# A change to a kernel

A Trainium2 kernel in raw Bass. Each change is traced through the code before it is run; then its result is given, and at the end why.

## The inputs

From the reference program:

~~~python
kernel_name = 'mk_macaron_d1_jaxref_r4_628b62'
_drawn_inputs = setup_inputs
def setup_inputs(seed: int=0):
    np.random.seed(seed)
    _w = jnp.asarray
    def _L0_attn_setup():
        import jax, jax.numpy as jnp
        import numpy as np
        N_HEAD = 16
        EPS = 1e-05
        ROPE_BASE = 10000.0
        key = jax.random.key(seed)
        ks = jax.random.split(key, 6)
        B, T, C = (2, 512, 256)
        s = 0.02
        return {'x': jax.random.normal(ks[0], (B, T, C), dtype=jnp.float32), 'wq': jax.random.normal(ks[1], (C, C), dtype=jnp.float32) * s, 'wk': jax.random.normal(ks[2], (C, C), dtype=jnp.float32) * s, 'wv': jax.random.normal(ks[3], (C, C), dtype=jnp.float32) * s, 'wproj': jax.random.normal(ks[4], (C, C), dtype=jnp.float32) * s, 'g_rms': jnp.ones((C // N_HEAD,), dtype=jnp.float32)}
    _L0_attn_in = _L0_attn_setup()
    def _L0_ffn_setup():
        import jax, jax.numpy as jnp
        import numpy as np
        D_MODEL = 256
        EXPERT_DIM = 1024
        N_EXPERTS = 8
        CAP_FACTOR = 0.5
        key = jax.random.key(seed)
        ks = jax.random.split(key, 7)
        inp = {'input': jax.random.normal(ks[0], (4, 1024, D_MODEL), dtype=jnp.float32), 'w_switch': jax.random.normal(ks[1], (D_MODEL, N_EXPERTS), dtype=jnp.float32) * 0.02, 'b_switch': jnp.zeros((N_EXPERTS,), jnp.float32), 'w1': jax.random.normal(ks[2], (N_EXPERTS, D_MODEL, EXPERT_DIM), dtype=jnp.float32) * 0.02, 'b1': jnp.zeros((N_EXPERTS, EXPERT_DIM), jnp.float32), 'w2': jax.random.normal(ks[3], (N_EXPERTS, EXPERT_DIM, D_MODEL), dtype=jnp.float32) * 0.02, 'b2': jnp.zeros((N_EXPERTS, D_MODEL), jnp.float32)}
        return inp
    _L0_ffn_in = _L0_ffn_setup()
    _d = {'L0_attn_x': _L0_attn_in['x'], 'L0_attn_wq': _L0_attn_in['wq'], 'L0_attn_wk': _L0_attn_in['wk'], 'L0_attn_wv': _L0_attn_in['wv'], 'L0_attn_wproj': _L0_attn_in['wproj'], 'L0_attn_g_rms': _L0_attn_in['g_rms'], 'L0_ffn_w_switch': _L0_ffn_in['w_switch'], 'L0_ffn_b_switch': _L0_ffn_in['b_switch'], 'L0_ffn_w1': _L0_ffn_in['w1'], 'L0_ffn_b1': _L0_ffn_in['b1'], 'L0_ffn_w2': _L0_ffn_in['w2'], 'L0_ffn_b2': _L0_ffn_in['b2']}
    _x0 = _d['L0_attn_x']
    _d['L0_attn_x'] = jax.random.normal(jax.random.fold_in(jax.random.key(seed), 1), (8, 1024, 256), dtype=_x0.dtype)
    del _x0
    return _d
def setup_inputs(seed=0):
    import zlib
    import numpy as np
    out = dict(_drawn_inputs(seed))
    spreads = {'L0_attn_g_rms': (1.0, 0.6),
     'L0_ffn_b_switch': (0.0, 0.1),
     'L0_ffn_b1': (0.0, 0.1),
     'L0_ffn_b2': (0.0, 0.1)}
    factors = {'L0_attn_wq': 4.119, 'L0_attn_wk': 4.151, 'L0_attn_wv': 2.873}
    for name, (base, spread) in spreads.items():
        noise = np.random.default_rng([zlib.crc32(name.encode()), seed]).standard_normal(out[name].shape)
        drawn = base * np.exp(spread * noise) if base else spread * noise
        out[name] = jnp.asarray(drawn.astype(out[name].dtype))
    for name, factor in factors.items():
        out[name] = (out[name] * factor).astype(out[name].dtype)
    return out
~~~

## The kernel

This version passes the check below. Parts that the changes do not touch are left out, as marked.

~~~python
import numpy as np
import concourse.bass as bass
from concourse import mybir
from collections import namedtuple
from contextlib import ExitStack
F32 = mybir.dt.float32
F32R = mybir.dt.float32r
BF16 = mybir.dt.bfloat16
I32 = mybir.dt.int32
ALU = mybir.AluOpType
ACT = mybir.ActivationFunctionType
AX = mybir.AxisListType
D = 256
H = 16
HD = 16
SEQ = 1024
NE = 8
HID = 1024
EPS = 1e-5
PIECE_Q = (0, 0, 1)
PIECE_K = (0, 1, 0)
ROWS_S, ROWS_ST = 49, 51
ROW, SENT = 516, 260
XC, SCC, TKC, MUC, RSC = 256, 512, 513, 514, 515
RELU_DVE = (3, 6)
UNIT = 16
BATCH = 64
LAG = 20
LATE = 2
HEADS, HEADS_ALONE = (1, 3, 0, 2), (0, 1, 2, 3)
RECIP = 21
EARLY = 12
XT_AT = (9, 10, 11, 12)
QK_AT = (16, 18, 20, 22, 24, 26, 28, 30)
ROOT_AT = (24, 32)
VALUES_AT = (52, 54, 56, 57)
PIECES = ((29, 0, 0), (31, 0, 1), (37, 0, 2), (39, 0, 3), (41, 1, 0), (43, 1, 1), (45, 1, 2), (47, 1, 3))
PIECES_0 = ((40, 0, 0), (41, 0, 2), (42, 1, 0), (43, 1, 2), (0, 1, 1), (1, 1, 3), (2, 0, 1), (4, 0, 3))
BEGIN = {1: 4, 2: 55, **{b: BATCH * (b - 1) - EARLY for b in range(3, 8)}}
PROJ_AT = (32, 33, 34, 35, 36, 37, 38, 39)
Way = namedtuple("Way", "stats mean inverse bias normal transposes turned logits logits_out back shift exp softmax "
                        "onehot count counted slots own settle scatter")
FIRST = (
# ... lines 44 to 76 left out
FIRST_END = 242
LEAVE = 43
LATER = Way(stats=[LEAVE - 8 + i for i in range(8)], mean=LEAVE, inverse=LEAVE, bias=LEAVE,
            normal=[LEAVE + 1 + i for i in range(4)], transposes=[LEAVE + t for t in (3, 4, 6, 8)],
            turned=[LEAVE + t for t in (3, 4, 6, 8)], logits=LEAVE + 10, logits_out=LEAVE + 10, back=LEAVE + 11,
            shift=LEAVE + 12, exp=LEAVE + 13, softmax=LEAVE + 14, onehot=LEAVE + 16, count=LEAVE + 19,
            counted=LEAVE + 19, slots=LEAVE + 20, own=LEAVE + 18,
            settle=[LEAVE + 23 + i for i in range(4)], scatter=[LEAVE + 27 + i for i in range(8)])
LAST = LEAVE + 35
AGAIN = (1, 48, 30, 2, 22, 6, 9)
AGAIN_AT = {17: 7, 18: 7, 19: 7, 20: 5}
RING = (4, 5, 6)
V_BANK = 7
RING_ALONE = (4, 5, 6, 1, 2, 3)
PRE, POST = 6, 7
class Own:
    def __init__(self, sem):
        self.sem, self.n = sem, 0
    def out(self, inst):
        inst.then_inc(self.sem, 1)
        self.n += 1
    def wait(self, e):
        e.wait_ge(self.sem, self.n)
class Side:
    def __init__(self):
        self.live = []
    def begin(self, base, gen):
        at = next(gen, None)
        if at is not None:
            self.live.append([base, base + at, gen])
    def run(self, n):
        for s in self.live:
            while s[1] is not None and s[1] <= n:
                at = next(s[2], None)
                s[1] = None if at is None else s[0] + at
        self.live = [s for s in self.live if s[1] is not None]
def way_of(c, NB):
    return LATER if c >= NB else FIRST[c]
def values_at(b, g):
    return VALUES_AT[g] - (4 if b == 2 else 0) if b else BATCH - 5 + g
def pieces(b, first=0, count=8):
    table = PIECES if b else PIECES_0
    for k in range(first, first + count):
        at, hf, j = table[k]
        yield k, at, hf, j, sum(p[1] == hf for p in table[:k])
def prepare(side, n, b, pre_x, split, values=None):
    side.begin(n, pre_x(b))
    side.begin(n, split(b) if b else split(b, 0, 4))
    if values is not None:
        for g in range(4):
            side.begin(n, values(b, g))
def build_program(nc, NB, x_in, wqkv, wproj, gq, wsw, bsw, w1, b1, w2, b2, cst, out):
    T = NB * SEQ
    NT = T // 128
    CAP = T // (2 * NE)
    CT = CAP // 128
    SLOTS = NE * CAP
    NU = NB * 4
    NS = NU * UNIT
    buf_d = [nc.dram_tensor(f"buf{i}", (SLOTS, SENT), F32, kind="Internal").ap() for i in range(2)]
    x2_d = nc.dram_tensor("x2d", (T, D), F32, kind="Internal").ap()
    after_d = [x2_d, out]
    rs_d = [nc.dram_tensor(f"rs{i}", (4, SEQ), F32, kind="Internal").ap() for i in range(2)]
    qs_d = [nc.dram_tensor(f"qs{i}", (2, 2 * D, SEQ), F32, kind="Internal").ap() for i in range(2)]
    ctx = ExitStack()
    with ctx:
        def sb(name, shape, dt=F32):
            return ctx.enter_context(nc.sbuf_tensor(name, shape, dt))
        def sem(name):
            return ctx.enter_context(nc.semaphore(name))
        def sems(name, n):
            return [sem(f"{name}{i}") for i in range(n)]
        QX = sb("QX", [128, 8, ROW])
        XTH = sb("XTH", [128, 2, SEQ], F32R)
# ... lines 151 to 153 left out
        XTP = nc.alloc_sbuf_tensor_at("XTP", [128, 2, SEQ], F32, offset=xt_at)
        XTL = nc.alloc_sbuf_tensor_at("XTL", [128, 2, SEQ], F32R, offset=xt_at)
        LT = sb("LT", [128, 256])
        CST = sb("CST", [128, 256 + NT + 64 + 64 + 128])
        CC = CST[:, 0:128].rearrange("p (t d) -> p t d", t=8)
        SS_ = CST[:, 128:256].rearrange("p (t d) -> p t d", t=8)
        TOK = CST[:, 256:256 + NT]
        o = 256 + NT
        DESC = CST[:, o:o + 64].rearrange("p (t e) -> p t e", e=8)
        ECAP = CST[:, o + 64:o + 128].rearrange("p (t e) -> p t e", e=8)
        IDN = CST[:, o + 128:o + 256]
        TRI = sb("TRI", [128, 128], BF16)
        ONES = sb("ONES", [128, 128], BF16)
        NEGH = sb("NEGH", [128, 32])
        GQ = sb("GQ", [128, 2, 16])
        TA = sb("TA", [128, 8, 2, 16])
        TB = sb("TB", [128, 8, 2, 16])
        WQH = sb("WQH", [128, 2, 768], F32R)
# ... lines 172 to 174 left out
        WQKV = nc.alloc_sbuf_tensor_at("WQKV", [128, 2, 768], F32, offset=wq_at)
        WQL = nc.alloc_sbuf_tensor_at("WQL", [128, 2, 768], F32R, offset=wq_at)
        WP = sb("WP", [128, 2, D])
        WSW = sb("WSW", [128, 2, 32])
        BSW = sb("BSW", [128, NE])
        B1 = sb("B1", [128, NE, 8])
        ST6 = sb("ST6", [128, 3, 8, 6])
        MV = sb("MV", [128, 3, 8, 2])
        VE = sb("VE", [128, 3, 8])
        SM = [sb(f"SM{i}", [128, 11, 64]) for i in range(2)]
        OHB = sb("OHB", [128, 3, 8, 8], BF16)
        CB = sb("CB", [128, 8], BF16)
        CF = sb("CF", [128, 2, 8])
        IDX = sb("IDX", [128, 2, NT], I32)
        NMX = sb("NMX", [128, 2, 32])
        MT = sb("MT", [32, 2, 2, 128], F32R)
        MR = sb("MR", [32, 2, 128])
        RS = sb("RS", [128, 3, 8])
        NB_ = sb("NB", [128, 3, 8])
        AB = sb("AB", [128, 2, 2, 8])
        RQ = sb("RQ", [128, 2, 128])
        RY = sb("RY", [128, 2, 128])
        RT = sb("RT", [128, 2, 128])
        RC = sb("RC", [128, 2, 32])
# ... lines 199 to 203 left out
        def put(name, shape, dt=F32, here=None):
            off = at[0] if here is None else here
            n = int(np.prod(shape[1:])) * (2 if dt == BF16 else 4) // 4
            if here is None:
                at[0] += n
            assert off + n <= words, (name, off, n)
            return nc.alloc_sbuf_tensor_at(name, shape, dt, offset=arena_at + 4 * off)
        def put2(name, shape):
            here = at[0]
            return put(name, shape), put(name + "R", shape, F32R, here=here)
        QK = put("QK", [128, 3, 512])
        T3 = put("T3", [128, 512])
        SQ = put("SQ", [128, 512])
        qr_at = at[0]
        QR = put("QR", [128, 8, 512])
        PX = put("PX", [128, 8, 256], here=qr_at + 2048)
        HI = put("HI", [128, 2, 512], F32R)
        R1, LO = put2("R1", [128, 2, 512])
        V17 = [put(f"V17{i}", [128, 8, H, 17]) for i in range(2)]
        QF = [put(f"QF{i}", [128, 2048], F32R) for i in range(3)]
        KF = [put(f"KF{i}", [128, 2048], F32R) for i in range(3)]
        PB = [put(f"PB{i}", [128, 2048]) for i in range(3)]
        YU = put("YU", [128, 2, 512])
        YT = put("YT", [128, 2, 1024])
        SB = put("SB", [128, 1024])
# ... lines 229 to 233 left out
        ZW = 4 * SENT
        ZT = put("ZT", [128, ZW])
        TRIF = put("TRIF", [128, 128])
        ONESF = put("ONESF", [128, 128])
        nx_at = at[0]
        HL, HLR = put2("HL", [128, 8, CAP])
        HHR = put("HHR", [128, 8, CAP], F32R)
        BL, BLR = put2("BL", [128, 2, CAP])
        BHR = put("BHR", [128, 2, CAP], F32R)
        BUF = [put(f"BUF{i}", [128, CT, SENT]) for i in range(3)]
        XB = put("XB", [128, CT, D])
        YO = [put(f"YO{i}", [128, CT, D]) for i in range(2)]
        B2 = put("B2", [128, NE, D])
        SIX = put("SIX", [128, NE, CT], I32)
        at[0] = nx_at
        xbuf = [QX] + [put(f"NX{i}", [128, 8, ROW]) for i in range(4)]
        SM += [put("SM2", [128, 11, 64])]
        XTP2 = put("XTP2", [128, 2, SEQ])
        PS = ctx.enter_context(nc.psum_tensor("PS", [128, 8, 512], F32))
        ld_cst, ld_par, ld_gq, ld_big, ld_b2 = sem("ld_cst"), sem("ld_par"), sem("ld_gq"), sem("ld_big"), sem("ld_b2")
        ld_tri = sem("ld_tri")
        ld_x, ld_px, ld_qx = sems("ld_x", NB), sem("ld_px"), sem("ld_qx")
        ld_w, ld_buf = sems("ld_w", 2), sems("ld_buf", 3)
        zeroed = sems("zeroed", 2)
        scat, st_x, st_o, st_y = sems("scat", 8), sems("st_x", NB), sems("st_o", 4), sems("st_y", 2)
        st_q, ld_u, ld_m = sems("st_q", 2), sems("ld_u", 3), sems("ld_m", 3)
        set_z, set_up, set_act = sem("set_z"), sem("set_up"), sem("set_act")
        ln_dev, ln_x0 = sem("ln_dev"), sem("ln_x0")
        ln_ve, ln_rs, ln_xn = sem("ln_ve"), sem("ln_rs"), sem("ln_xn")
        pn_ve, pn_rs, pn_xn = sem("pn_ve"), sem("pn_rs"), sem("pn_xn")
        xtq_full, xtq_out, lg_full, lg_out = sem("xtq_full"), sem("xtq_out"), sem("lg_full"), sem("lg_out")
        lt_full, lt_out, set_w = sem("lt_full"), sem("lt_out"), sem("set_w")
        rt_sub, rt_exp, rt_oh, rt_cb, rt_idx = sem("rt_sub"), sem("rt_exp"), sem("rt_oh"), sem("rt_cb"), sem("rt_idx")
        rt_sc, rt_ab = sem("rt_sc"), sem("rt_ab")
        cum_full, cum_out, settled = sem("cum_full"), sem("cum_out"), sem("settled")
        xb_done, bt_full, bt_out, bt_hi, bt_lo = sem("xb_done"), sem("bt_full"), sem("bt_out"), sem("bt_hi"), sem("bt_lo")
        w1_hi, w1_lo, w2_hi, w2_lo = sem("w1_hi"), sem("w1_lo"), sem("w2_hi"), sem("w2_lo")
        l1_full, h_act, h_dve, h_hi, h_lo = sem("l1_full"), sem("h_act"), sem("h_dve"), sem("h_hi"), sem("h_lo")
        l2_full, yo_sum, yo_done = sem("l2_full"), sem("yo_sum"), sem("yo_done")
        xt_full, xt_raw, xt_lo, v_full, v_out = sem("xt_full"), sem("xt_raw"), sem("xt_lo"), sem("v_full"), sem("v_out")
        qk_full, qk_out, qk_sq, sq_sum, rq_root, rope_free, rope_out = (
            sem("qk_full"), sem("qk_out"), sem("qk_sq"), sem("sq_sum"), sem("rq_root"), sem("rope_free"), sems("rope_out", 2))
        sp_full, sp_raw, sp_lo = sem("sp_full"), sem("sp_raw"), sems("sp_lo", 2)
        s_full, s_max, e_full, e_out, pv_full, pv_out = (
            sem("s_full"), sem("s_max"), sem("e_full"), sem("e_out"), sem("pv_full"), sem("pv_out"))
        mt_full, mt_hi, mt_out = sem("mt_full"), sem("mt_hi"), sem("mt_out")
        wq_hi, wq_lo = sem("wq_hi"), sem("wq_lo")
        ld_y, ld_rc, y_rec, st_rc, ld_sb, y_mul = (
            sem("ld_y"), sem("ld_rc"), sem("y_rec"), sems("st_rc", 2), sem("ld_sb"), sem("y_mul"))
        pj_full, pj_out, res_out = sem("pj_full"), sem("pj_out"), sem("res_out")
        own_v, own_a = Own(sem("own_v")), Own(sem("own_a"))
        own_g = Own(sem("own_g"))
        place = {}
        def xtq_bank(c, g):
            return g if c < NB else place["xtq", 4 * c + g]
        def lg_bank(c):
            return 4 + c % 2 if c < NB else place["lg", c]
        def lt_bank(c):
            return 7 if c < NB else place["lt", c]
        def cum_bank(c):
            return 6 if c < NB else place["cum", c]
        def xtq(c, g):
            return (XTP2 if c < NB and c % 2 else XTP)[:, :, g * 256:(g + 1) * 256]
        def heads(j):
            return HEADS if j < NS - LAG else HEADS_ALONE
        def batch_x(c):
            return xbuf[c % 5] if c < NB else QX
        def h_evicted(X, c8):
            n = sum(i in RELU_DVE for i in range(c8 + 1))
            if c8 in RELU_DVE:
                return h_dve, len(RELU_DVE) * X + n
            return h_act, (8 - len(RELU_DVE)) * X + c8 + 1 - n
        def rows(dram, b):
            return dram[b * SEQ:(b + 1) * SEQ, :].rearrange("(t p) d -> p t d", p=128)
        zw = SLOTS * SENT // 128 // ZW
        def sync_program(e):
            def zero(i, z):
                e.dma_start(buf_d[i].rearrange("(p z r) d -> z p (r d)", p=128, z=zw)[z], ZT[:, :]).then_inc(zeroed[i], 16)
            def load_w(X):
                k, x = X % 2, X % NE
                if X >= 2:
                    e.wait_ge(l2_full, 4 * (X - 1))
                e.dma_start(W1[k][:, :, :], w1[x].rearrange("(c p) n -> p c n", p=128)).then_inc(ld_w[k], 16)
                e.dma_start(W2[k][:, :, :], w2[x].rearrange("(k p) n -> p k n", p=128)).then_inc(ld_w[k], 16)
            def load_buf(X):
                ph, x = divmod(X, NE)
                if x >= 3:
                    e.wait_ge(yo_done, 4 * (X - 2))
                e.dma_start(BUF[x % 3][:, :, :],
                            buf_d[ph][x * CAP:(x + 1) * CAP, :].rearrange("(c p) d -> p c d", p=128)
                            ).then_inc(ld_buf[x % 3], 16)
            def experts(ph):
                for i in range(8):
                    e.wait_ge(scat[i], 16 * NB * (ph + 1))
                if ph:
                    e.wait_ge(pv_out, 2 * NU)
                    e.wait_ge(pj_full, 8 * NB)
                for x in range(3):
                    load_buf(NE * ph + x)
                e.dma_start(B2[:, :, :], b2.partition_broadcast(128)).then_inc(ld_b2, 16)
                for x in range(NE):
                    X = NE * ph + x
                    if x + 2 < NE:
                        load_w(X + 2)
                    if x + 3 < NE:
                        load_buf(X + 3)
                    if ph == 0:
                        for z in range(x * zw // NE, (x + 1) * zw // NE):
                            zero(1, z)
            def store_x(c):
                e.wait_ge(settled, 8 * c + 8)
                e.dma_start(rows(after_d[c // NB], c % NB), batch_x(c)[:, :, 0:D]).then_inc(st_x[c] if c < NB else st_o[c % 4], 16)
            def load_px(b):
                if b:
                    e.wait_ge(sp_full, 8 * b if b > 1 else 6)
                e.dma_start(PX[:, :, :], rows(x2_d, b)).then_inc(ld_px, 16)
            def stores(b, first=0, count=8):
                for k, at, hf, j, m in pieces(b, first, count):
                    yield at + 3
                    e.wait_ge(sp_lo[hf], 4 * b + m + 1)
                    if b >= 2 and k == 0:
                        for u in range(4 * b - 8, 4 * b - 4):
                            e.wait_ge(ld_u[u % 3], 192 * (u // 3 + 1))
                    for pc, src in enumerate((HI, LO)):
                        e.dma_start(qs_d[b % 2][pc, j * 128:(j + 1) * 128, hf * 512:(hf + 1) * 512],
                                    src[:, k % 2, :].bitcast(F32)).then_inc(st_q[k % 2], 16)
# ... lines 360 to 376 left out
            def load_max(u):
                e.wait_ge(mt_out, u + 1)
                for pc in range(2):
                    for ab in range(2):
                        row = 64 * ab + ROWS_S + pc
                        e.dma_start(QF[u % 3][row:row + 1, :].bitcast(F32).rearrange("q (a n) -> q a n", n=128),
                                    MT[16 * ab:16 * ab + 16, u % 2, pc, :].bitcast(F32)).then_inc(ld_m[u % 3], 16)
# ... lines 384 to 399 left out
            def spread(u):
                q, half = divmod(u, 2)
                e.wait_ge(y_rec, u + 1)
                e.dma_start(rs_d[u % 2].rearrange("h (i x) -> (h i) x", x=32), RC[:, u % 2, :]).then_inc(st_rc[u % 2], 16)
                yield LAG + LATE + RECIP + 2
                e.wait_ge(st_rc[u % 2], 16 * (u // 2 + 1))
                if half == 0 and q:
                    e.wait_ge(y_mul, 2 * q)
                for h in range(4):
                    row = 64 * half + 16 * h
                    e.dma_start(SB[row:row + 16, :], rs_d[u % 2][h:h + 1, :].to_broadcast([16, SEQ])).then_inc(ld_sb, 16)
            def load_qx(b):
                if b:
                    e.wait_ge(st_o[(b - 1) % 4], 16 * ((b - 1) // 4 + 1))
                    for i in range(8):
                        e.wait_ge(scat[i], 16 * (NB + b))
                e.dma_start(QX[:, :, XC:XC + D], rows(x2_d, b)).then_inc(ld_qx, 16)
            def unit(u):
                if u + 1 < NU and u % 4 < 3:
                    yield 5
                    load_unit(u + 1)
                yield 18
                load_max(u)
                yield LAG + LATE + 16
                gather(u)
                yield LAG + LATE + RECIP + 1
                yield from spread(u)
            def before(b):
                yield -3
                load_px(b)
                yield from stores(b) if b else stores(b, 0, 4)
                if b == 0:
                    load_unit(0)
                else:
                    yield BATCH * (b - 1) + (52 if b > 1 else 57) - BEGIN[b]
                    load_unit(4 * b)
            def after(b):
                yield 16
                load_qx(b)
                yield LEAVE + 28
                store_x(NB + b)
            def load_x(c):
                e.dma_start(batch_x(c)[:, :, XC:XC + D], rows(x_in, c)).then_inc(ld_x[c], 16)
# ... lines 443 to 510 left out
        def tensor_program(e):
            busy = {}
            def take(bank):
                if bank in busy:
                    e.wait_ge(*busy[bank])
            def transposes(bank, blocks):
                for j, block in enumerate(blocks):
                    m = e.transpose(PS[:, bank, j * 128:(j + 1) * 128], block, IDN)
                return m
            ringed, banks = [0], list(RING)
            def ring(kind, i):
                bank = place[kind, i] = banks[ringed[0] % len(banks)]
                ringed[0] += 1
                return bank
# ... lines 525 to 537 left out
            def route(c):
# ... lines 539 to 572 left out
                m.then_inc(cum_full, 1)
                busy[bank] = (cum_out, c + 1)
            def experts(ph):
                def gathered(X):
                    for g in range(0, CT, 2):
                        bank = PRE + g // 2
                        e.wait_ge(xb_done, 4 * X + g + 2)
                        take(bank)
                        transposes(bank, [XB[:, g + i, c * 128:(c + 1) * 128] for c in range(2) for i in range(2)]
                                   ).then_inc(bt_full, 1)
                        busy[bank] = (bt_out, 2 * X + g // 2 + 1)
                for bank in range(8):
                    take(bank)
                for i in range(8):
                    e.wait_ge(scat[i], 16 * NB * (ph + 1))
                again(AGAIN[4])
                gathered(NE * ph)
                again(AGAIN[5])
                for x in range(NE):
                    X = NE * ph + x
                    k = x % 2
                    e.wait_ge(w1_lo, 4 * X + 4)
                    e.wait_ge(bt_lo, 2 * X + 2)
                    for c8 in range(8):
                        bank = c8 % 2
                        take(bank)
                        for c in range(2):
                            lo, hi = W1L[k][:, c, c8 * 128:(c8 + 1) * 128], W1H[:, c, c8 * 128:(c8 + 1) * 128]
                            e.matmul(PS[:, bank, 0:CAP], lo, BHR[:, c, :], start=(c == 0), stop=False)
                            e.matmul(PS[:, bank, 0:CAP], hi, BLR[:, c, :], start=False, stop=False)
                            m = e.matmul(PS[:, bank, 0:CAP], hi, BHR[:, c, :], start=False, stop=(c == 1))
                        m.then_inc(l1_full, 1)
                        busy[bank] = h_evicted(X, c8)
                    if x + 1 < NE:
                        gathered(X + 1)
# ... lines 608 to 639 left out
            def projected(y, t, lo, hi):
                for c in range(2):
                    for x, w in ((XTL, WQH), (XTH, WQL), (XTH, WQH)):
                        m = e.matmul(y, x[:, c, t * 128:(t + 1) * 128], w[:, c, lo:hi],
                                     start=(c == 0 and x is XTL), stop=(c == 1 and x is XTH and w is WQH))
                return m
            def split(b, first=0, count=8):
                for k, at, hf, j, m in pieces(b, first, count):
                    yield at
                    e.wait_ge(rope_out[hf], 4 * b + 4)
                    bank = ring("split", 8 * b + k)
                    take(bank)
                    transposes(bank, [QR[:, 4 * hf + i, j * 128:(j + 1) * 128] for i in range(4)]).then_inc(sp_full, 1)
                    busy[bank] = (sp_raw, 8 * b + k + 1)
            def values(b, g):
                yield values_at(b, g)
                e.wait_ge(xt_lo, 4 * b + g + 1)
                bank = ring("v", 4 * b + g)
                take(bank)
                for i in range(2):
                    m = projected(PS[:, bank, i * 256:(i + 1) * 256], 2 * g + i, 512, 768)
                m.then_inc(v_full, 1)
                busy[bank] = (v_out, 4 * b + g + 1)
            def post(b):
                for t in range(8):
                    yield PROJ_AT[t]
                    e.wait_ge(y_mul, 4 * b + 4)
                    bank = ring("pj", 8 * b + t)
                    take(bank)
                    for c in range(2):
                        m = e.matmul(PS[:, bank, 0:256], YT[:, c, t * 128:(t + 1) * 128], WP[:, c, :],
                                     start=(c == 0), stop=(c == 1))
                    m.then_inc(pj_full, 1)
                    busy[bank] = (pj_out, 8 * b + t + 1)
            def maxima(u):
                yield 16
                e.wait_ge(s_max, 32 * u + 32)
                bank = ring("mt", u)
                take(bank)
                e.transpose(PS[0:32, bank, 0:128], NMX[:, u % 2, :], IDN).then_inc(mt_full, 1)
                busy[bank] = (mt_hi, u + 1)
# ... lines 681 to 720 left out
            def again(times, bank=0):
                for i in range(times):
                    e.matmul(PS[:, bank, :], ONES[:, :], ONES[:, :].unsqueeze(1).to_broadcast([128, 4, 128]),
                             start=True, stop=True)
            def between():
                yield LAG + LATE
                e.wait_ge(pv_out, 2 * NU)
                again(AGAIN[1])
                yield PROJ_AT[7] + 1
                again(AGAIN[2])
                for g in range(4):
                    yield LATER.transposes[g] + 1
                    again(AGAIN[3])
# ... lines 734 to 795 left out
        def scalar_program(e):
            def normalized(xx, dev, k, rs, n, xn, when, count=8):
                src, dst = xx
                for i in range(count):
                    yield when[i // 2]
                    if i == 0:
                        e.wait_ge(rs, n + 1)
                    e.activation(dst(i), src(i), ACT.Identity, scale=dev(i), bias=NB_[:, k, i:i + 1]
                                 ).then_inc(xn, 1)
# ... lines 805 to 817 left out
            def turned(c):
                way = way_of(c, NB)
                for g in range(4):
                    yield way.turned[g]
                    e.wait_ge(xtq_full, 4 * c + g + 1)
                    if 2 <= c < NB and g == 0:
                        e.wait_ge(lg_full, c - 1)
                    e.copy(xtq(c, g), PS[:, xtq_bank(c, g), :].rearrange("p (a n) -> p a n", a=2)).then_inc(xtq_out, 1)
            def route(c):
                way = way_of(c, NB)
# ... lines 828 to 830 left out
                if c:
                    e.wait_ge(lt_full, c)
                e.copy(LT[:, :], PS[:, lg_bank(c), 0:256]).then_inc(lg_out, 1)
                yield way.exp
                e.wait_ge(rt_sub, c + 1)
                e.activation(SM[k][:, 2, :], SM[k][:, 1, :], ACT.Exp).then_inc(rt_exp, 1)
                yield way.counted
                e.wait_ge(cum_full, c + 1)
                e.copy(SM[k][:, 5, :], PS[:, cum_bank(c), 0:64]).then_inc(cum_out, 1)
            def split_w1(X):
                k = X % 2
                e.wait_ge(ld_w[k], 32 * (X // 2 + 1))
                if X:
                    e.wait_ge(l1_full, 8 * X)
                for n in range(4):
                    c, h = divmod(n, 2)
                    e.copy(W1H[:, c, h * 512:h * 512 + 512], W1[k][:, c, h * 512:h * 512 + 512]).then_inc(w1_hi, 1)
            def split_w2(X):
                k = X % 2
                e.wait_ge(ld_w[k], 32 * (X // 2 + 1))
                if X >= 2:
                    e.wait_ge(l2_full, 4 * (X - 1))
                for n in range(4):
                    e.copy(W2H[k][:, 2 * n:2 * n + 2, :], W2[k][:, 2 * n:2 * n + 2, :]).then_inc(w2_hi, 1)
            def experts(ph):
                def gathered(X):
                    if X:
                        e.wait_ge(l1_full, 8 * X)
                    for g in range(0, CT, 2):
                        cols = slice(g * 128, (g + 2) * 128)
                        e.wait_ge(bt_full, 2 * X + g // 2 + 1)
                        e.copy(BL[:, :, cols], PS[:, PRE + g // 2, :].rearrange("p (a n) -> p a n", a=2)
                               ).then_inc(bt_out, 1)
                        e.wait_ge(bt_out, 2 * X + g // 2 + 1)
                        e.copy(BHR[:, :, cols], BL[:, :, cols]).then_inc(bt_hi, 1)
                gathered(NE * ph)
                for x in range(NE):
                    X = NE * ph + x
                    if X:
                        e.wait_ge(l2_full, 4 * X)
                    for c8 in range(8):
                        e.wait_ge(l1_full, 8 * X + c8 + 1)
                        if c8 not in RELU_DVE:
                            e.activation(HL[:, c8, :], PS[:, c8 % 2, 0:CAP], ACT.Relu, bias=B1[:, x, c8:c8 + 1]
                                         ).then_inc(h_act, 1)
                        e.wait_ge(*h_evicted(X, c8))
                        e.copy(HHR[:, c8, :], HL[:, c8, :]).then_inc(h_hi, 1)
                    if x + 1 < NE:
                        gathered(X + 1)
                        split_w1(X + 1)
                        split_w2(X + 1)
            def pre_x(b):
                if b == 0:
                    yield from normalized([lambda i: PX[:, i, :]] * 2, lambda i: RS[:, 0, i:i + 1], 0, pn_rs, b, pn_xn, [6 + i for i in range(4)])
                for g in range(4):
                    yield XT_AT[g]
                    e.wait_ge(xt_full, 4 * b + g + 1)
                    src = PS[:, place["xt", 4 * b + g], :].rearrange("p (a n) -> p a n", a=2)
                    e.copy(XTH[:, :, g * 256:(g + 1) * 256], src)
                    e.copy(XTP[:, :, g * 256:(g + 1) * 256], src).then_inc(xt_raw, 1)
                for t in range(8):
                    yield QK_AT[t]
# ... lines 893 to 895 left out
                    if n >= 3:
                        e.wait_ge(rope_free, n - 2)
                    e.copy(QK[:, n % 3, :], PS[:, bank, :]).then_inc(qk_out, 1)
                    if n:
                        e.wait_ge(sq_sum, n)
                    e.activation(SQ[:, :], PS[:, bank, :], ACT.Square).then_inc(qk_sq, 1)
            def split(b, first=0, count=8):
                for k, at, hf, j, m in pieces(b, first, count):
                    n = 8 * b + k
                    yield at
                    e.wait_ge(sp_full, n + 1)
                    if n >= 2:
                        e.wait_ge(st_q[n % 2], 32 * (n // 2))
                    e.copy(HI[:, n % 2, :], PS[:, place["split", n], :])
                    e.copy(R1[:, n % 2, :], PS[:, place["split", n], :]).then_inc(sp_raw, 1)
            def values(b, g):
                yield values_at(b, g)
                e.wait_ge(v_full, 4 * b + g + 1)
                if g == 0:
                    e.wait_ge(set_up, 2)
                    if b >= 2:
                        e.wait_ge(pv_full, 64 * (b - 1))
                e.copy(V17[b % 2][:, 2 * g:2 * g + 2, :, 0:16],
                       PS[:, place["v", 4 * b + g], :].rearrange("p (t h d) -> p t h d", t=2, h=H)).then_inc(v_out, 1)
            def post(b):
                for t in range(8):
                    yield PROJ_AT[t]
                    e.wait_ge(pj_full, 8 * b + t + 1)
                    if t == 0 and b:
                        e.wait_ge(st_o[(b - 1) % 4], 16 * ((b - 1) // 4 + 1))
                    e.copy(QX[:, t, 0:D], PS[:, place["pj", 8 * b + t], 0:256]).then_inc(pj_out, 1)
            def maxima(u):
                yield 16
                e.wait_ge(mt_full, u + 1)
                if u >= 2:
                    e.wait_ge(ld_m[(u - 2) % 3], 64 * ((u - 2) // 3 + 1))
                e.copy(MT[:, u % 2, 0, :], PS[0:32, place["mt", u], 0:128])
                e.copy(MR[:, u % 2, :], PS[0:32, place["mt", u], 0:128]).then_inc(mt_hi, 1)
            def exponential(j, i):
                h, tile = heads(j)[i], 4 * j + i
                e.wait_ge(e_full, tile + 1)
                if j >= 3 and i == 0:
                    e.wait_ge(pv_full, j - 2)
                e.activation(PB[j % 3][:, h * 512:(h + 1) * 512], PS[:, place["e", tile], :], ACT.Exp
                             ).then_inc(e_out, 1)
            def weighed(j):
                u, r = divmod(j, UNIT)
                th, sbk = divmod(r, 8)
                if sbk == 7:
                    e.wait_ge(pv_full, j + 1)
                    if u:
                        e.wait_ge(ld_y, 64 * u)
                        e.wait_ge(ld_rc, 64 * u)
                    e.copy(YU[:, th, :], PS[:, V_BANK, :]).then_inc(pv_out, 1)
            e.wait_ge(set_z, 1)
            e.activation(LT[:, 0:1], ZT[:, 0:1], ACT.Exp)
# ... lines 952 to 963 left out
            e.wait_ge(ld_big, 48)
            e.copy(WQH[:, :, :], WQKV[:, :, :]).then_inc(wq_hi, 1)
            for k in range(NB):
                e.wait_ge(st_x[k], 16)
# ... lines 968 to 975 left out
            def ones():
                for k in range(3):
                    for t in (QF[k], KF[k]):
                        e.copy(t[32:64, :], ONES[32:64, 0:1].to_broadcast([32, 2048]))
                        e.copy(t[96:128, :], ONES[96:128, 0:1].to_broadcast([32, 2048])).then_inc(set_act, 1)
                    yield BATCH - 1
            side.begin(0, ones())
# ... lines 983 to 1019 left out
        def vector_program(e):
# ... lines 1021 to 1036 left out
            def route(c):
# ... lines 1038 to 1040 left out
                def here(i):
                    if c < NB:
                        if i == 0:
                            e.wait_ge(ld_x[c], 16)
                            if c >= 3:
                                e.wait_ge(ln_dev, c - 2)
                    elif i % 2 == 0:
                        e.wait_ge(res_out, 4 * b + i // 2 + 1)
                src = lambda i: xx[:, i, XC:XC + D]
                yield from moments(c % 3 if c < NB else 1, src, way.stats, way.mean, here, ln_ve, xx[:, :, MUC])
                if c < NB:
# ... lines 1052 to 1056 left out
                    if c == 0:
                        for i in range(4, 8):
                            e.tensor_scalar(xx[:, i, 0:D], src(i), MV[:, k3, i, 0:1], xx[:, i, RSC:RSC + 1],
                                            ALU.subtract, ALU.mult).then_inc(ln_x0, 1)
                v = lambda j: SM[k][:, j, :].rearrange("p (t e) -> p t e", e=8)
                s8 = lambda j: SM[k][:, 9, j * 8:j * 8 + 8]
# ... lines 1063 to 1073 left out
                own.wait(e)
                e.tensor_tensor(v(1), v(0), bc(s8(0)), ALU.subtract).then_inc(rt_sub, 1)
                yield way.softmax
                e.wait_ge(rt_exp, c + 1)
# ... lines 1078 to 1144 left out
            def split_w1(X):
                k = X % 2
                for n in range(4):
                    c, h = divmod(n, 2)
                    part = slice(h * 512, h * 512 + 512)
                    e.wait_ge(w1_hi, 4 * X + n + 1)
                    e.tensor_tensor(W1L[k][:, c, part], W1[k][:, c, part], W1H[:, c, part].bitcast(F32), ALU.subtract
                                    ).then_inc(w1_lo, 1)
            def split_w2(X):
                k = X % 2
                for n in range(4):
                    part = slice(2 * n, 2 * n + 2)
                    e.wait_ge(w2_hi, 4 * X + n + 1)
                    e.tensor_tensor(W2L[k][:, part, :], W2[k][:, part, :], W2H[k][:, part, :].bitcast(F32),
                                    ALU.subtract).then_inc(w2_lo, 1)
            def experts(ph):
                def gathered(X):
                    for g in range(0, CT, 2):
                        cols = slice(g * 128, (g + 2) * 128)
                        e.wait_ge(bt_hi, 2 * X + g // 2 + 1)
                        e.tensor_tensor(BLR[:, :, cols], BL[:, :, cols], BHR[:, :, cols].bitcast(F32), ALU.subtract
                                        ).then_inc(bt_lo, 1)
                e.wait_ge(ld_buf[0], 16 * (3 * ph + 1))
                for g in range(CT):
                    e.tensor_scalar(XB[:, g, :], BUF[0][:, g, 0:D], BUF[0][:, g, MUC - XC:MUC - XC + 1],
                                    BUF[0][:, g, RSC - XC:RSC - XC + 1], ALU.subtract, ALU.mult).then_inc(xb_done, 1)
                gathered(NE * ph)
                for x in range(NE):
                    X = NE * ph + x
                    k, q = x % 2, x % 3
                    for c8 in range(8):
                        if c8 in RELU_DVE:
                            e.wait_ge(l1_full, 8 * X + c8 + 1)
                            e.tensor_scalar(HL[:, c8, :], PS[:, c8 % 2, 0:CAP], B1[:, x, c8:c8 + 1], 0.0,
                                            ALU.add, ALU.max).then_inc(h_dve, 1)
                        e.wait_ge(h_hi, 8 * X + c8 + 1)
                        e.tensor_tensor(HLR[:, c8, :], HL[:, c8, :], HHR[:, c8, :].bitcast(F32), ALU.subtract
                                        ).then_inc(h_lo, 1)
                    if x + 1 < NE:
                        gathered(X + 1)
                        split_w1(X + 1)
                        split_w2(X + 1)
                    e.wait_ge(ld_buf[q], 16 * ((3, 3, 2)[q] * ph + x // 3 + 1))
                    own.out(e.tensor_scalar(SIX[:, x, :], BUF[q][:, :, TKC - XC], -1.0, float(T), ALU.mult, ALU.add))
                    if x == 0:
                        e.wait_ge(ld_b2, 16 * (ph + 1))
                    if X >= 2:
                        e.wait_ge(st_y[k], 64 * (X // 2))
                    for s in range(CT):
                        e.wait_ge(l2_full, 4 * X + s + 1)
                        e.tensor_tensor(YO[k][:, s, :], PS[:, 2 + s, 0:D], B2[:, x, :], ALU.add).then_inc(yo_sum, 1)
                    for s in range(CT):
                        e.wait_ge(yo_sum, 4 * X + s + 1)
                        e.scalar_tensor_tensor(YO[k][:, s, :], YO[k][:, s, :], BUF[q][:, s, SCC - XC:SCC - XC + 1],
                                               BUF[q][:, s, 0:D], ALU.mult, ALU.add).then_inc(yo_done, 1)
            def pre_x(b):
                def here(i):
                    if i == 0:
                        e.wait_ge(ld_px, 16 * (b + 1))
# ... lines 1204 to 1222 left out
            def split(b, first=0, count=8):
                for k, at, hf, j, m in pieces(b, first, count):
                    if k < 4 and b == 0:
                        yield at + 1
                        e.wait_ge(sp_raw, 8 * b + k + 1)
                        e.tensor_tensor(LO[:, k % 2, :], R1[:, k % 2, :], HI[:, k % 2, :].bitcast(F32), ALU.subtract
                                        ).then_inc(sp_lo[hf], 1)
            def maxima(u):
                p = u % 2
                yield UNIT + 1
                e.wait_ge(mt_hi, u + 1)
                e.tensor_tensor(MT[:, p, 1, :], MR[:, p, :], MT[:, p, 0, :].bitcast(F32), ALU.subtract
                                ).then_inc(mt_out, 1)
            def sums(u):
                yield LAG + LATE + RECIP
                e.wait_ge(ld_rc, 64 * (u + 1))
                e.reciprocal(RC[:, u % 2, :], RC[:, u % 2, :]).then_inc(y_rec, 1)
            def maximum(n, i):
                u, r = divmod(n, UNIT)
                tile = 2 * n + i
                e.wait_ge(s_full, tile + 1)
                at = 16 * i + r
                e.tensor_reduce(NMX[:, u % 2, at:at + 1], PS[:, 2 * i:2 * i + 2, :], AX.XY, ALU.max, negate=True
                                ).then_inc(s_max, 1)
# ... lines 1247 to 1328 left out
        def scale(e, n):
            t = n % 8
            hf, kk = divmod(t, 4)
            e.tensor_tensor(g32(QR[:, t, :]), g32(QR[:, t, :]),
                            RY[:, hf, 32 * kk:32 * kk + 32].unsqueeze(2).to_broadcast([128, 32, 16]), ALU.mult
                            ).then_inc(rope_out[hf], 1)
        def gpsimd_program(e):
            own = own_g
            def inverse(k, ve, rs, n, dev=None):
                e.wait_ge(ve, n + 1)
                own.out(e.tensor_tensor(RS[:, k, :], VE[:, k, :], NEGH[:, 0:8], ALU.pow))
                own.wait(e)
                if dev is not None:
                    e.tensor_copy(dev, RS[:, k, :])
                own.out(e.tensor_tensor(NB_[:, k, :], MV[:, k, :, 0], RS[:, k, :], ALU.mult))
                own.wait(e)
                e.tensor_scalar(NB_[:, k, :], NB_[:, k, :], -1.0, None, ALU.mult).then_inc(rs, 1)
            def scatter(c):
# ... lines 1347 to 1352 left out
                for i in range(8):
                    yield way.scatter[i]
                    if c:
                        e.wait_ge(scat[i], 16 * c)
                    e.indirect_dma_start(
                        out=buf_d[ph], out_offset=bass.IndirectOffsetOnAxis(ap=IDX[:, ph, b * 8 + i:b * 8 + i + 1], axis=0),
                        in_=xx[:, i, XC:ROW], in_offset=None, bounds_check=SLOTS - 1, oob_is_err=False
                        ).then_inc(scat[i], 16)
            def experts(ph):
                def normalized(X):
                    x = X % NE
                    q = x % 3
                    e.wait_ge(ld_buf[q], 16 * ((3, 3, 2)[q] * ph + x // 3 + 1))
                    e.wait_ge(bt_full, 2 * X)
                    for g in range(CT):
                        e.tensor_scalar(XB[:, g, :], BUF[q][:, g, 0:D], BUF[q][:, g, MUC - XC:MUC - XC + 1],
                                        BUF[q][:, g, RSC - XC:RSC - XC + 1], ALU.subtract, ALU.mult).then_inc(xb_done, 1)
                normalized(NE * ph + 1)
                for k in range(4 if ph else NB):
                    e.wait_ge(*((st_o[k], 16 * NB // 4) if ph else (st_x[k], 16)))
                for x in range(NE):
                    X = NE * ph + x
                    k = x % 2
                    if x + 2 < NE:
                        normalized(X + 2)
                    for s in range(CT):
                        e.wait_ge(yo_done, 4 * X + s + 1)
                        e.indirect_dma_start(
# ... lines 1381 to 1402 left out
            def normalized(src, dst, k, xn):
                for i in range(8):
                    e.tensor_scalar(dst(i), src(i), RS[:, k, i:i + 1], NB_[:, k, i:i + 1], ALU.mult, ALU.add
                                    ).then_inc(xn, 1)
# ... lines 1407 to 1434 left out
            def split(b, first=0, count=8):
                for k, at, hf, j, m in pieces(b, first, count):
                    if b or k >= 4:
                        yield at + 1
                        e.wait_ge(sp_raw, 8 * b + k + 1)
                        e.tensor_tensor(LO[:, k % 2, :], R1[:, k % 2, :], HI[:, k % 2, :].bitcast(F32), ALU.subtract
                                        ).then_inc(sp_lo[hf], 1)
            def post(b):
                for g in range(4):
                    yield PROJ_AT[2 * g + 1] + 1
                    e.wait_ge(pj_out, 8 * b + 2 * g + 2)
                    e.wait_ge(ld_qx, 16 * (b + 1))
                    e.tensor_tensor(QX[:, 2 * g:2 * g + 2, XC:XC + D], QX[:, 2 * g:2 * g + 2, 0:D],
                                    QX[:, 2 * g:2 * g + 2, XC:XC + D], ALU.add).then_inc(res_out, 1)
            def sums(u):
                q, half = divmod(u, 2)
                if half:
                    yield LAG + LATE + RECIP + 4
                    e.wait_ge(ld_sb, 64 * (u + 1))
                    e.wait_ge(ld_y, 64 * (u + 1))
                    for th in range(2):
                        part = slice(th * 512, th * 512 + 512)
                        e.tensor_tensor(YT[:, q % 2, part], YT[:, q % 2, part], SB[:, part], ALU.mult).then_inc(y_mul, 1)
# ... lines 1458 to 1484 left out
            e.wait_ge(wq_hi, 1)
            e.tensor_tensor(WQL[:, :, :], WQKV[:, :, :], WQH[:, :, :].bitcast(F32), ALU.subtract).then_inc(wq_lo, 1)
            experts(0)
            prepare(side, 0, 0, pre_x, split)
# ... lines 1489 to 1511 left out
def shape_constants(NB):
    T = NB * SEQ
    NT = T // 128
    inv = (1.0 / np.float32(10000.0) ** (np.arange(0, HD, 2, dtype=np.float32) / np.float32(HD))).astype(np.float32)
    fr = np.outer(np.arange(SEQ, dtype=np.float32), inv).astype(np.float32)
    def bf16(a):
        w = np.ascontiguousarray(a.astype(np.float32)).view(np.uint32)
        w = (w + 0x7FFF + ((w >> 16) & 1)) & np.uint32(0xFFFF0000)
        return w.view(np.float32)
# ... lines 1521 to 1526 left out
    desc = np.tile(8 - e, (128, 8))
    ecap = np.tile(e * cap, (128, 8))
# ... lines 1529 to 1547 left out
def kernel(**inputs):
    import concourse.bacc as _bacc
    from concourse.bass_utils import run_bass_kernel_spmd as _run
    a = {k: np.asarray(v) for k, v in inputs.items()}
    shape = a["L0_attn_x"].shape
    arrays = laid_out(a)
    nc = _bacc.Bacc("TRN2", target_bir_lowering=False, num_devices=1)
    aps = [nc.dram_tensor(k, v.shape, F32, kind="ExternalInput").ap() for k, v in arrays.items()]
    out = nc.dram_tensor("out_x", (shape[0] * SEQ, D), F32, kind="ExternalOutput").ap()
    build_program(nc, shape[0], *aps, out)
    r = _run(nc, [arrays], core_ids=[0])
    return r.results[0]["out_x"].reshape(shape)
~~~

## The check

Each version is built for the chip and then run in the instruction-level simulator with its race detector on. The run must end, and the outputs must be finite and agree with the reference within bounds. A version can fail by a data race, a semaphore race, a deadlock, NaN or inf, wrong values, a read of memory that it has not written, or a refusal by the build. The simulator fills memory that was never written with NaN and refuses most reads of bytes that still belong to an earlier tile. The race detector takes semaphore waits and drains, with what follows from them, as order. Queue order serves between TensorE's matmuls and transposes, except in the row-tile case below; on another engine it does not order a compute instruction's write after an earlier compute instruction's read, whatever the distance. It also counts as data races, when nothing orders them, two engines on one PSUM bank and 32-partition quadrant, reads included; two matmuls from different row tiles of one tiling mode into one bank and quadrant; and two Pool instructions in which different Q7 cores both read or both write the same 16 partitions, the cores being counted from each operand's start partition. A wait on an engine's compute instruction covers its earlier compute instructions. Most reads of SBUF or PSUM bytes last written under another tensor's name are refused, padding included.

## Change 1, to the kernel above

~~~diff
--- before.py
+++ after.py
@@ -83,7 +83,7 @@
             counted=LEAVE + 19, slots=LEAVE + 20, own=LEAVE + 18,
             settle=[LEAVE + 23 + i for i in range(4)], scatter=[LEAVE + 27 + i for i in range(8)])
 LAST = LEAVE + 35
-AGAIN = (1, 48, 30, 2, 22, 6, 9)
+AGAIN = (1, 48, 30, 2, 14, 3, 9)
 AGAIN_AT = {17: 7, 18: 7, 19: 7, 20: 5}
 RING = (4, 5, 6)
 V_BANK = 7
@@ -253,7 +253,7 @@
         ld_cst, ld_par, ld_gq, ld_big, ld_b2 = sem("ld_cst"), sem("ld_par"), sem("ld_gq"), sem("ld_big"), sem("ld_b2")
         ld_tri = sem("ld_tri")
         ld_x, ld_px, ld_qx = sems("ld_x", NB), sem("ld_px"), sem("ld_qx")
-        ld_w, ld_buf = sems("ld_w", 2), sems("ld_buf", 3)
+        ld_w, ld_buf, ld_first = sems("ld_w", 2), sems("ld_buf", 3), sems("ld_first", CT)
         zeroed = sems("zeroed", 2)
         scat, st_x, st_o, st_y = sems("scat", 8), sems("st_x", NB), sems("st_o", 4), sems("st_y", 2)
         st_q, ld_u, ld_m = sems("st_q", 2), sems("ld_u", 3), sems("ld_m", 3)
@@ -303,6 +303,8 @@
             if c8 in RELU_DVE:
                 return h_dve, len(RELU_DVE) * X + n
             return h_act, (8 - len(RELU_DVE)) * X + c8 + 1 - n
+        def buf_in(x, ph):
+            return 16 * ((2, 3, 2)[x % 3] * ph + x // 3 + (1 if x % 3 else 0))
         def rows(dram, b):
             return dram[b * SEQ:(b + 1) * SEQ, :].rearrange("(t p) d -> p t d", p=128)
         zw = SLOTS * SENT // 128 // ZW
@@ -328,7 +330,11 @@
                 if ph:
                     e.wait_ge(pv_out, 2 * NU)
                     e.wait_ge(pj_full, 8 * NB)
-                for x in range(3):
+                for g in range(CT):
+                    e.dma_start(BUF[0][:, g, :], buf_d[ph][g * 128:(g + 1) * 128, :]).then_inc(ld_first[g], 16)
+                for g in range(CT):
+                    e.wait_ge(ld_first[g], 16 * (ph + 1))
+                for x in range(1, 3):
                     load_buf(NE * ph + x)
                 e.dma_start(B2[:, :, :], b2.partition_broadcast(128)).then_inc(ld_b2, 16)
                 for x in range(NE):
@@ -863,7 +869,10 @@
                                ).then_inc(bt_out, 1)
                         e.wait_ge(bt_out, 2 * X + g // 2 + 1)
                         e.copy(BHR[:, :, cols], BL[:, :, cols]).then_inc(bt_hi, 1)
-                gathered(NE * ph)
+                for g in range(0, CT, 2):
+                    e.wait_ge(bt_full, 2 * NE * ph + g // 2 + 1)
+                    e.copy(BHR[:, :, g * 128:(g + 2) * 128], PS[:, PRE + g // 2, :].rearrange("p (a n) -> p a n", a=2)
+                           ).then_inc(bt_hi, 1)
                 for x in range(NE):
                     X = NE * ph + x
                     if X:
@@ -1164,11 +1173,20 @@
                         e.wait_ge(bt_hi, 2 * X + g // 2 + 1)
                         e.tensor_tensor(BLR[:, :, cols], BL[:, :, cols], BHR[:, :, cols].bitcast(F32), ALU.subtract
                                         ).then_inc(bt_lo, 1)
-                e.wait_ge(ld_buf[0], 16 * (3 * ph + 1))
                 for g in range(CT):
+                    e.wait_ge(ld_first[g], 16 * (ph + 1))
                     e.tensor_scalar(XB[:, g, :], BUF[0][:, g, 0:D], BUF[0][:, g, MUC - XC:MUC - XC + 1],
                                     BUF[0][:, g, RSC - XC:RSC - XC + 1], ALU.subtract, ALU.mult).then_inc(xb_done, 1)
-                gathered(NE * ph)
+                for g in range(0, CT, 2):
+                    cols = slice(g * 128, (g + 2) * 128)
+                    n = 2 * NE * ph + g // 2 + 1
+                    e.wait_ge(bt_full, n)
+                    e.tensor_copy(BL[:, :, cols], PS[:, PRE + g // 2, :].rearrange("p (a n) -> p a n", a=2)
+                                  ).then_inc(bt_out, 1)
+                    e.wait_ge(bt_out, n)
+                    e.wait_ge(bt_hi, n)
+                    e.tensor_tensor(BLR[:, :, cols], BL[:, :, cols], BHR[:, :, cols].bitcast(F32), ALU.subtract
+                                    ).then_inc(bt_lo, 1)
                 for x in range(NE):
                     X = NE * ph + x
                     k, q = x % 2, x % 3
@@ -1184,7 +1202,8 @@
                         gathered(X + 1)
                         split_w1(X + 1)
                         split_w2(X + 1)
-                    e.wait_ge(ld_buf[q], 16 * ((3, 3, 2)[q] * ph + x // 3 + 1))
+                    if x:
+                        e.wait_ge(ld_buf[q], buf_in(x, ph))
                     own.out(e.tensor_scalar(SIX[:, x, :], BUF[q][:, :, TKC - XC], -1.0, float(T), ALU.mult, ALU.add))
                     if x == 0:
                         e.wait_ge(ld_b2, 16 * (ph + 1))
@@ -1362,7 +1381,7 @@
                 def normalized(X):
                     x = X % NE
                     q = x % 3
-                    e.wait_ge(ld_buf[q], 16 * ((3, 3, 2)[q] * ph + x // 3 + 1))
+                    e.wait_ge(ld_buf[q], buf_in(x, ph))
                     e.wait_ge(bt_full, 2 * X)
                     for g in range(CT):
                         e.tensor_scalar(XB[:, g, :], BUF[q][:, g, 0:D], BUF[q][:, g, MUC - XC:MUC - XC + 1],
~~~

### Trace

1. The diff, hunk by hunk.
- `AGAIN`: entries 4 and 5 go from 22, 6 to 14, 3. These are the filler matmul counts into PSUM bank 0 in the TensorE `experts`.
- Semaphores: adds `ld_first`, `CT` of them.
- `buf_in(x, ph)`: new wait values for `ld_buf`.
- Sync `experts`: `BUF[0]` of the first expert is loaded in `CT` DMAs on `ld_first[g]`, followed by waits on them. `load_buf` then runs for x = 1, 2 only.
- Scalar `experts`: `gathered(NE * ph)` is replaced by one copy per bank from `PS[:, PRE + g // 2, :]` into `BHR`, after `bt_full`, incrementing `bt_hi`.
- Vector `experts`: waits on `ld_first[g]`. New `tensor_copy` from the same PSUM bank into `BL` after `bt_full`, incrementing `bt_out`, then the subtraction into `BLR`.
- Vector: the `ld_buf[q]` wait is skipped for x = 0 and otherwise uses `buf_in`.
- GpSimd `normalized`: uses `buf_in`.

2. Sizes. NB = 8, T = 8192, CAP = 8192 // 16 = 512, CT = 4, PRE = 6. The loop `range(0, CT, 2)` gives g = 0 (bank 6) and g = 2 (bank 7). Four semaphores are added against the 256 on the core, of which some are reserved. The printed declarations come to roughly 130, so the addition fits.

3. `AGAIN`. `again` issues `start=True, stop=True` matmuls into bank 0, after `for bank in range(8): take(bank)`. Only the count falls; no semaphore is attached to them, and the first layer-one group restarts bank 0 with `start=(c == 0)`. Ordering and values are unchanged.

4. `ld_buf` counts. Per phase `load_buf` now runs for x = 1..7: x = 1, 2 up front, and x + 3 = 3..7 in the loop. Slot 0 takes x = 3, 6 (2 loads), slot 1 takes x = 1, 4, 7 (3), slot 2 takes x = 2, 5 (2). That matches `(2, 3, 2)`.
- ph 0: x = 1 gives 16·(0+0+1) = 16; x = 2 gives 16; x = 3 gives 16·(1+0) = 16, the first load on slot 0; x = 6 gives 32; x = 7 gives 16·(2+1) = 48.
- ph 1: x = 1 gives 16·(3+1) = 64; x = 2 gives 16·(2+1) = 48; x = 3 gives 16·(2+1) = 48; x = 5 gives 16·(2+1+1) = 64; x = 7 gives 16·(3+2+1) = 96.
Each equals the total after that load. `normalized` is called for X = NE·ph+1 and X+2 up to x = 7, never for x = 0. Within a phase, two loads on one slot are separated by `e.wait_ge(yo_done, 4 * (X - 2))`, which stays.

5. `ld_first`. One DMA per semaphore per phase, so 16·(ph+1) is the full count. Rows `g * 128:(g + 1) * 128` of `buf_d[ph]` are chunk g of expert 0, the same as `(c p) d -> p c d` gave; shape [128, 260] on both sides. The DMAs stand behind the `scat`, `pv_out` and `pj_full` waits where the old load stood. Can the skipped wait at x = 0 let `SIX` read `BUF[0]` early? VectorE has already passed `e.wait_ge(ld_first[g], 16 * (ph + 1))` for all four g before the x loop. That closes it. Readers of `BUF` in the left-out part of the GpSimd `experts` are not printed.

6. `bt_out`, `bt_hi`, `bt_lo` counts. For the first expert `bt_out` is now raised by VectorE, twice, and `bt_hi` by ScalarE, twice. Totals per expert stay 2. TensorE records `busy[bank] = (bt_out, 2 * X + g // 2 + 1)`: values 1, 2 for ph 0, and 17, 18 for ph 1, matching `n = 2 * NE * ph + g // 2 + 1`. Could ScalarE's later increments of `bt_out` meet these waits? Its `gathered(X + 1)` waits on `l1_full` ≥ 8(X+1), which follows `e.wait_ge(bt_lo, 2 * X + 2)` on TensorE, which follows both VectorE copies. The order of increments is fixed. No cycle arises: `xb_done` → `bt_full` → `bt_hi`, `bt_out` → `bt_lo` → layer one.

7. Who reads bank 6 after the first transposes? TensorE: `transposes(bank, ...).then_inc(bt_full, 1)`, raising `bt_full` to 1 for ph 0, g = 0.
- ScalarE: `e.wait_ge(bt_full, 2 * NE * ph + g // 2 + 1)`, value 1, then `e.copy(BHR[...], PS[:, PRE + g // 2, :]...)`, all 128 partitions of bank 6.
- VectorE: `e.wait_ge(bt_full, n)`, value 1, then `e.tensor_copy(BL[:, :, cols], PS[:, PRE + g // 2, :]...)`, all 128 partitions of bank 6.
Does anything order the two reads? ScalarE waits on neither `bt_out` nor `bt_lo` before its copy. VectorE's `e.wait_ge(bt_hi, n)` comes after its `tensor_copy`, not before. Before that copy VectorE has waited on `ld_first` and `bt_full` only, and neither follows ScalarE's copy, which itself needs `bt_full`. In the old code ScalarE alone read the bank, and `BHR` was taken from `BL` in SBUF. The Trainium skill, "PSUM — Partial Sum Buffer", states that a ScalarE read and a VectorE read on one bank and quadrant collide, reads against reads included. The check counts such a pair as a data race. The pair is unordered on every schedule.

8. Second trip, g = 2, bank 7, n = 2. VectorE has passed `bt_hi` ≥ 1, which covers ScalarE's read of bank 6 only. ScalarE's read of bank 7 and VectorE's read of bank 7 both wait on `bt_full` ≥ 2 alone, so the same conflict repeats. It repeats again in ph 1 at n = 17, 18.

9. Reuse of bank 6 by TensorE. `take(bank)` in `gathered(X + 1)` waits on `bt_out` ≥ 1, which now covers only VectorE's read. Is ScalarE's read covered? TensorE earlier waited `bt_lo` ≥ 2X+2, and each `bt_lo` increment follows `e.wait_ge(bt_hi, n)`. ScalarE's reads are therefore complete before the overwrite.

10. Waits removed with ScalarE's `gathered(NE * ph)`: `if X: e.wait_ge(l1_full, 8 * X)` for X = 8, and the `bt_out` wait. For ph 1 the write of `BHR` must follow the layer-one matmuls of X = 7; ScalarE waited `l1_full` ≥ 8·7+7+1 = 64 in its own c8 loop of phase 0. VectorE's new write of `BL` in ph 1 must follow ScalarE's read of `BL` for X = 7 (covered by VectorE's `bt_hi` wait in `gathered(7)`) and its own subtraction (covered through `bt_lo` → TensorE → `bt_full`). Those close.

11. Operands. VectorE reads one fp32 PSUM input shaped [128, 2, 256] and writes fp32 `BL[:, :, cols]`, also [128, 2, 256]. ScalarE copying PSUM into an F32R tile has the form of `e.copy(XTH[...], src)`; ScalarE may read PSUM and write SBUF. `BL` is written under its own name before the subtraction reads it, with `e.wait_ge(bt_out, n)` between. `BHR` holds the rounding of the same values as before.

12. Weighing. Counts, shapes and values close, and no cycle was found. One fault stands: in phase 0, ScalarE and VectorE both read PSUM bank 6, then bank 7, released by the same `bt_full` value with no wait between them. It does not depend on timing, and it is met at the first expert of the first phase. The forecast is a data race of the PSUM bank kind.

Verdict before the run: it fails with a data race (chance of passing: 4 in 100).

### Result

The version failed with a data race.

~~~text
PsumBankConflict: PSUM bank conflict (core 0): Activation READ(PS) and the earlier DVE READ(PS) both use PSUM bank 6, partitions 0-31, and nothing orders them: the earlier instruction is DVE instruction #425 and engine Activation is only synchronized with DVE instructions through #422.
Prior Instruction I-23616 : DVE TensorCopy wait:S[bt_full]>=1 out=[dt.float32@BL_92_set:[[1024, 128], [512, 2], [1, 256]]] in=[dt.float32@PS_set+3072:[[4096, 128], [1, 512]]]  update:S[bt_out]++1
Current Instruction I-15990 : ACT TensorCopy wait:S[bt_full]>=1 out=[dt.float32r@BHR_94_set:[[1024, 128], [512, 2], [1, 256]]] in=[dt.float32@PS_set+3072:[[4096, 128], [1, 512]]]  update:S[bt_hi]++1
~~~

## Trying a fix

Step 7 found it: ACT's `BHR` copy and DVE #425, the `BL` copy, read bank 6 behind `bt_full` alone. ACT knows DVE through #422, the second `xb_done`. Moving `bt_hi` before `tensor_copy` orders both reads, and cures step 8's bank 7 and phase 1 too.

~~~diff
--- before.py
+++ after.py
@@ -1182,8 +1182,8 @@
                     n = 2 * NE * ph + g // 2 + 1
                     e.wait_ge(bt_full, n)
+                    e.wait_ge(bt_hi, n)
                     e.tensor_copy(BL[:, :, cols], PS[:, PRE + g // 2, :].rearrange("p (a n) -> p a n", a=2)
                                   ).then_inc(bt_out, 1)
                     e.wait_ge(bt_out, n)
-                    e.wait_ge(bt_hi, n)
                     e.tensor_tensor(BLR[:, :, cols], BL[:, :, cols], BHR[:, :, cols].bitcast(F32), ALU.subtract
                                     ).then_inc(bt_lo, 1)
~~~

VectorE now reads each bank only after ScalarE's read has raised `bt_hi`, and `bt_out` then covers both reads for TensorE. ScalarE needs only `bt_full`, whose `xb_done` inputs VectorE issued earlier, so no cycle arises. The subtraction still follows both operands, and no count moves. The remaining risk is a fault the bank conflict hid: the new `ld_first` loads, `buf_in`, or arena bytes whose earlier users are in left-out lines. That seems small. Chance of passing: 88 in 100.

The patched version passed the check.

The pass confirms that both banks' reads are ordered in both phases, and that the new loads, the `buf_in` values and the counts hold in this check. The patched version was not run on a chip. The patch cures the fault. It gives up only the overlap of the two reads of a bank. VectorE's `e.wait_ge(bt_full, n)` is now redundant, since `bt_hi` follows it. No hunk was tested alone.

## Why change 1 failed

The check, and the Trainium skill, "PSUM — Partial Sum Buffer", decide it: two engines on one bank and quadrant collide, reads included. By that page a chip is harmed too where the two reads meet in time: it raises `PSUM_COLLISION`, and colliding readers mostly get wrong data (not run here).

The trace in hindsight. Step 7 decided it and holds. Step 8 extended it rightly to bank 7 and to n = 17, 18. The failing run stopped at bank 6, so those were not seen to fail; the patched version orders them with the same `bt_hi` wait. The `buf_in` values of step 4 recount correctly and stand unchanged. Step 2's semaphore total was an estimate and somewhat low: the printed declarations come to 139 before the four are added, and the build accepted them. Step 5 left unprinted `BUF` readers open; the patched version keeps the new load and passed. Step 9 argued the reuse of bank 6 through `bt_lo`; in the patched version `bt_out` covers ScalarE's read as well.

To carry over. When two engines access the same PSUM bank and 32-partition quadrant, reads included, check that one access is ordered after the other's completion, by semaphore waits or drains, with what follows from them. A shared wait on the producer orders neither read against the other.
